# A change to a kernel

A Trainium2 kernel in raw Bass. Each change is traced through the code before it is run; then its result is given, and at the end why.

## The inputs

From the reference program:

~~~python
kernel_name = 'mk_gnn_resnorm_d4_gnn_r16_31a1ea'
~~~

The reference program's inputs, by name, type and shape:

~~~text
x: float32 [3125, 64]
src: int32 [103125]
dst: int32 [103125]
edge_attr_16: float32 [103125, 16]
edge_type_16: int32 [103125]
edge_type_4: int32 [103125]
edge_weight1: float32 [103125, 1]
L0_gnn_We: float32 [16, 64]
L0_gnn_be: float32 [64]
L0_gnn_W1: float32 [64, 64]
L0_gnn_b1: float32 [64]
L0_gnn_W2: float32 [64, 64]
L0_gnn_b2: float32 [64]
L1_gnn_We1: float32 [64, 128]
L1_gnn_as_e1: float32 [8, 16]
L1_gnn_ad_e1: float32 [8, 16]
L1_gnn_b_e1: float32 [128]
L1_gnn_bn1_g: float32 [128]
L1_gnn_bn1_b: float32 [128]
L1_gnn_We2: float32 [128, 256]
L1_gnn_as_e2: float32 [8, 32]
L1_gnn_ad_e2: float32 [8, 32]
L1_gnn_b_e2: float32 [32]
L1_gnn_Wd1: float32 [32, 128]
L1_gnn_as_d1: float32 [8, 16]
L1_gnn_ad_d1: float32 [8, 16]
L1_gnn_b_d1: float32 [128]
L1_gnn_bn2_g: float32 [128]
L1_gnn_bn2_b: float32 [128]
L1_gnn_Wd2: float32 [128, 512]
L1_gnn_as_d2: float32 [8, 64]
L1_gnn_ad_d2: float32 [8, 64]
L1_gnn_b_d2: float32 [64]
L2_gnn_W: float32 [4, 64, 64]
L2_gnn_b: float32 [4, 64]
L2_gnn_w_ih: float32 [192, 64]
L2_gnn_w_hh: float32 [192, 64]
L2_gnn_b_ih: float32 [192]
L2_gnn_b_hh: float32 [192]
L3_gnn_weight: float32 [16, 64, 64]
~~~

## The kernel

This version passes the check below. Parts that the changes do not touch are left out, as marked.

~~~python
from contextlib import ExitStack
import concourse.bass as bass
from concourse import mybir
ALU = mybir.AluOpType
ACT = mybir.ActivationFunctionType
# ... lines 6 to 15 stand in the diff
K = 13
NG = NT // K
R = 8 * K
BIG = 1.0e30
CHP = [(c, min(512, NP - c)) for c in range(0, NP, 512)]
CHUNKS = [(0, 4), (4, 4), (8, 4), (12, 1)]
NC_ = len(CHUNKS)
class Sig:
    def __init__(self, sem, step=1):
        self.sem, self.step, self.sent, self.taken = sem, step, 0, 0
    def one(self):
        self.sent += self.step
        return self.sem, self.step
    def now(self):
        return self.sem, self.sent
    def next(self):
        self.taken += self.step
        return self.sem, self.taken
def build(nc, I, out):
    with ExitStack() as ctx:
        ctx.enter_context(nc.allow_non_contiguous_dma(reason="bias columns"))
        v, a, t, g, s = nc.vector, nc.scalar, nc.tensor, nc.gpsimd, nc.sync
        def sb(name, shape, dt=F32):
            return ctx.enter_context(nc.sbuf_tensor(name, shape, dt))
        def sig(name):
            return Sig(ctx.enter_context(nc.semaphore(name)))
        def dsig(name):
            return Sig(ctx.enter_context(nc.semaphore(name)), 16)
        def dram(name, shape, dt=F32):
            return nc.dram_tensor(name, shape, dt).ap()
        ps = [ctx.enter_context(nc.psum_tensor(f"ps{i}", [128, 512], F32)) for i in range(8)]
        V, A, T = sig("dve_done"), sig("act_done"), sig("pe_done")
        t2v, t2a, a2v = sig("pe_for_dve"), sig("pe_for_act"), sig("act_for_dve")
        const = sig("pool_consts")
        ident = sb("ident", [128, 128])
        iota = sb("iota", [128, 128])
        ones = sb("ones", [1, 128])
        srcT = sb("srcT_s", [128, NT], I32)
        dstT = sb("dstT_s", [128, NT], I32)
        rel = sb("rel", [128, NT])
        ns = sb("ns", [SP, SL])
        ne = sb("ne", [SP, SL])
        first = sb("first", [SP, 1], I32)
        start = sb("start", [128, NB], I32)
        xn = sb("xn", [128, NB, D])
        pool = sb("pool", [128, NP + 1600 + 17150])
        xT = pool[:, 0:NP]
        wl = pool[:, NP:NP + 1600]
        arena = pool[:, NP + 1600:NP + 18750]
# ... lines 65 to 77 stand in the diff
        hmT = cst[0:8, 32:32 + R]
        hx = {16: cst[0:8, 160:288], 32: cst[0:8, 288:544], 64: cst[0:8, 544:1056]}
        sel = {32: cst[:, 1056:1088], 64: cst[:, 1088:1152]}
        small = sb("small", [128, 256])
        nsx = sb("nsx", [R, 2, 129])
        pnx = sb("pnx", [R, 2, 128])
        eqf = sb("eqf", [R, 2, 128])
# ... lines 85 to 88 left out
        lm = sb("lm", [R, 16])
        cf = sb("cf", [8, 2, K + 1])
        rrow = sb("rrow", [8, K])
        gxs = sb("gxs", [8, 2, K])
        gex = sb("gex", [128, 2, 4, K])
        junk = sb("junk", [R, K])
        cfc = sb("cfc", [R, 1])
# ... lines 96 to 101 stand in the diff
        cb = arena[0:SP, 3000:3016]
        ws = arena[0:SP, 8000:8000 + SL]
        sf, sa_, sb_ = (arena[0:SP, 5000 + SL * j:5000 + SL * (j + 1)] for j in range(3))
        wv = wsT[:, :].rearrange("p (q c) -> p c q", c=7)
# ... lines 106 to 111 stand in the diff
        def barrier():
            for e in (v, a, t, g, s):
                for x in (V, A, T):
                    if x.sent:
                        e.wait_ge(*x.now())
                for x in (t2v, t2a, a2v):
                    if x.sent:
                        e.wait_ge(*x.now())
# ... lines 120 to 122 left out
        def vector_scan(dst, src, back, init):
            v.wait_ge(*V.now())
            if back:
                v.tensor_tensor_scan(out=rv(dst), data0=rv(ne[:, :]), data1=rv(src), initial=init,
                                     op0=ALU.mult, op1=ALU.add).then_inc(*V.one())
            else:
                v.tensor_tensor_scan(out=dst, data0=ns[:, :], data1=src, initial=init,
                                     op0=ALU.mult, op1=ALU.add).then_inc(*V.one())
        def vector_carry(ends, back):
# ... lines 132 to 140 left out
            if back:
                v.tensor_tensor_scan(out=rv(cr[:, 0:SP - 1]), data0=rv(frow[0:1, 1, 1:SP]), data1=rv(er[:, 1:SP]),
                                     initial=0.0, op0=ALU.mult, op1=ALU.add).then_inc(*V.one())
            else:
                v.tensor_tensor_scan(out=cr[:, 1:SP], data0=frow[0:1, 0, 0:SP - 1], data1=er[:, 0:SP - 1],
                                     initial=0.0, op0=ALU.mult, op1=ALU.add).then_inc(*V.one())
# ... lines 147 to 150 left out
        def vector_prep():
# ... lines 152 to 190 left out
            v.tensor_tensor(out=ws, in0=sb_, in1=sf, op=ALU.mult).then_inc(*V.one())
# ... lines 192 to 194 left out
            for c0, m in ((0, 4), (4, 3)):
                v.wait_ge(*t2v.next())
                v.tensor_copy(wv[:, c0:c0 + m, :],
                              ps[c0 // 4][:, 0:SP * m].rearrange("p (c q) -> p c q", q=SP)).then_inc(*V.one())
            v.wait_ge(trow_in.sem, 16)
            v.tensor_tensor(out=whole, in0=ti[:, 0, :], in1=ti[:, 1, :], op=ALU.is_equal).then_inc(*V.one())
            v.wait_ge(*V.now())
            v.tensor_tensor(out=cont, in0=ti[:, 0, :], in1=ti[:, 2, :], op=ALU.is_equal).then_inc(*V.one())
            for o in (cont, whole):
                v.wait_ge(*V.now())
# ... lines 205 to 210 stand in the diff
            for i, (lo, hi) in enumerate(HALVES):
                mm = t.matmul(ps[i][:, 0:hi - lo], ones[0:1, 0:128], brow[:, lo:hi], start=True, stop=True)
            mm.then_inc(*t2v.one())
            t.wait_ge(*mark["cb"])
            for k in range(2):
                mm = t.transpose(ps[2][0:8, SP * k:SP * (k + 1)], cb[:, 8 * k:8 * k + 8], ident[0:SP, 0:SP])
            mm.then_inc(*t2v.one())
            cmp_, cr = small[0:SP, 248:249], small[0:1, SP:2 * SP]
            for back in (False, True):
                t.wait_ge(*mark["ends", back])
                t.transpose(ps[5][0:1, 0:SP], cmp_, ident[0:SP, 0:SP]).then_inc(*t2v.one())
                t.wait_ge(*mark["carried", back])
                t.transpose(ps[6][0:SP, 0:1], cr, ident[0:1, 0:1]).then_inc(*t2v.one())
            t.wait_ge(*mark["ws"])
            for c0, m in ((0, 4), (4, 3)):
                for c in range(c0, c0 + m):
                    mm = t.transpose(ps[c0 // 4][:, SP * (c - c0):SP * (c - c0) + SP],
                                     ws[:, 128 * c:128 * c + 128], ident[0:SP, 0:SP])
                mm.then_inc(*t2v.one())
        def gpsimd_prep():
            g.memset(ident[:, :], 0.0).then_inc(*const.one())
            g.iota(iota[:, :], [[1, 128]], base=0, channel_multiplier=0,
                   allow_small_or_imprecise_dtypes=True).then_inc(*const.one())
# ... lines 234 to 239 stand in the diff
            s.dma_start(cst[:, :], I["cst"][:, :]).then_inc(*lists.one())
            s.dma_start(dstS, I["dstS"][:, :]).then_inc(*lists.one())
            s.dma_start(xn[:, :, :], I["x"].rearrange("(b p) f -> p b f", p=128)).then_inc(*lists.one())
            s.dma_start(xT[0:D, :], I["xT"][:, :]).then_inc(*lists.one())
            s.dma_start(srcS, I["srcS"][:, :]).then_inc(*srcs_in.one())
            s.dma_start(ti.rearrange("h a t -> h (a t)"),
                        I["trow"].rearrange("a t -> (a t)").partition_broadcast(8)).then_inc(*trow_in.one())
            s.wait_ge(*mark["zeros"])
            s.dma_start(edge_d.rearrange("(p j) h -> p (j h)", p=128),
# ... lines 249 to 256 stand in the diff
            _, vals = nc.values_load_multi_w_load_instructions(
                dstT[0:1, s0:s0 + n], engines=[mybir.EngineType.DVE], min_val=0, max_val=N,
                skip_runtime_bounds_check_because="dstT is clamped to 0..N when it is loaded")
            return vals[gi * K - s0:gi * K - s0 + K]
        def vector_add_windows(gi, FA, o, added):
            regs = vector_windows(gi)
            for c, (k0, m) in enumerate(CHUNKS):
                bk = (NC_ * gi + c) % 6
                v.wait_ge(o["mm"].sem, NC_ * gi + c + 1)
                for i in range(m):
# ... lines 267 to 270 left out
                    add = v.tensor_tensor(out=win, in0=win, in1=ps[bk][0:FA, 128 * i:128 * i + 128], op=ALU.add)
                    add.then_inc(*(added.one() if i == m - 1 else V.one()))
        def gpsimd_gather(table, idx, gb, arrived, o):
            for gi in range(NG):
                b = gi % 2
                if gi >= 2:
                    g.wait_ge(o["mm"].sem, NC_ * (gi - 1))
                for k in range(K):
                    c = gi * K + k
                    g.indirect_dma_start(
                        out=gb[b][:, k, :], out_offset=None, in_=table,
                        in_offset=bass.IndirectOffsetOnAxis(ap=idx[:, c:c + 1], axis=0)).then_inc(*arrived[b].one())
# ... lines 283 to 285 left out
                v.wait_ge(o["mm"].sem, NC_ * (gi - 1))
# ... lines 287 to 289 left out
        def tensor_products(gi, msg, oh, FA, o, added):
            b = gi % 2
            for c, (k0, m) in enumerate(CHUNKS):
# ... lines 293 to 295 left out
                for i in range(m):
                    mm = t.matmul(ps[u % 6][0:FA, 128 * i:128 * i + 128], msg[:, k0 + i, :], oh[b][:, k0 + i, :],
# ... lines 298 to 340 left out
        def tensor_to_T():
            t.wait_ge(*mark["normed"])
            for j, b0 in enumerate(range(0, NB, 4)):
# ... lines 344 to 346 left out
                for b in range(b0, b0 + nb):
                    mm = t.transpose(ps[j % 4][0:D, 128 * (b - b0):128 * (b - b0) + 128], xn[:, b, :], ident[:, :])
# ... lines 349 to 356 left out
        def tensor_add_transposed(src):
            for j, b0 in enumerate(range(0, NB, 8)):
                nb = min(8, NB - b0)
                for b in range(b0, b0 + nb):
                    mm = t.transpose(ps[j % 4][:, D * (b - b0):D * (b - b0) + D], src[0:D, 128 * b:128 * b + 128],
                                     ident[0:D, 0:D])
                mm.then_inc(*t2v.one())
# ... lines 364 to 373 left out
        eam = sig("l0_edge_mm")
        o_m = 2 * K * 64 + 2 * K * 128
        mb = [arena[:, o_m + j * K * 65:o_m + (j + 1) * K * 65].rearrange("p (k f) -> p k f", f=65) for j in range(2)]
        o_e = o_m + 2 * K * 65
        ea = [arena[0:17, o_e + j * K * 128:o_e + (j + 1) * K * 128] for j in range(2)]
        deg, cum, onz = acc[64:65, 0:NP], xT[64:65, :], arena[64:65, 0:NP]
        gb0, oh0 = pass_buffers(64)
        o_l0, added_l0, arrived_l0 = pass_signals("l0")
        def vector_l0():
            v.wait_ge(*V.now())
            for j in range(2):
                v.memset(mb[j][:, :, 64:65], 1.0).then_inc(*V.one())
            mark["l0_ready"] = V.now()
            for gi in range(NG):
                b = gi % 2
                vector_onehot(gi, oh0, o_l0)
# ... lines 390 to 393 left out
                v.tensor_tensor(out=gb0[b][:, 0:8, :], in0=gb0[b][:, 0:8, :],
                                in1=ps[6][:, :].rearrange("p (k f) -> p k f", f=64), op=ALU.add).then_inc(*V.one())
                v.tensor_tensor(out=gb0[b][:, 8:K, :], in0=gb0[b][:, 8:K, :],
# ... lines 397 to 402 stand in the diff
        def scalar_l0():
            a.wait_ge(*mark["l0_ready"])
            for gi in range(NG):
                b = gi % 2
                if gi >= 2:
                    a.wait_ge(o_l0["mm"].sem, NC_ * (gi - 1))
                a.wait_ge(*mark["l0_pre", gi])
                a.activation(mb[b][:, :, 0:64], gb0[b], ACT.Relu).then_inc(*o_l0["msg"].one())
        def tensor_l0():
            t.wait_ge(*w0.now())
            for gi in range(NG):
# ... lines 414 to 417 left out
                for k in range(K):
                    mm = t.matmul(ps[6 + k // 8][:, 64 * (k % 8):64 * (k % 8) + 64], ea[b][:, 128 * k:128 * k + 128],
                                  We, start=True, stop=True)
                mm.then_inc(*eam.one())
# ... lines 422 to 424 left out
        def sync_l0():
            s.dma_start(We[0:16, :], I["L0_gnn_We"][:, :]).then_inc(*w0.one())
            s.dma_start(We[16:17, :], I["L0_gnn_be"].unsqueeze(0)).then_inc(*w0.one())
            s.dma_start(W1, I["L0_gnn_W1"][:, :]).then_inc(*w0.one())
            s.dma_start(W2, I["L0_gnn_W2"][:, :]).then_inc(*w0.one())
            s.dma_start(b1, I["L0_gnn_b1"].unsqueeze(1)).then_inc(*w0.one())
            s.dma_start(b2, I["L0_gnn_b2"].unsqueeze(0)).then_inc(*w0.one())
            s.wait_ge(*mark["l0_ready"])
            s.wait_ge(*zeroed.now())
            for gi in range(NG):
                b = gi % 2
# ... lines 436 to 441 stand in the diff
            gpsimd_gather(I["x"], srcT, gb0, arrived_l0, o_l0)
        vector_l0()
        scalar_l0()
# ... lines 445 to 447 left out
        def vector_l0_end():
# ... lines 449 to 451 left out
            v.tensor_tensor_scan(out=cum, data0=onz, data1=deg, initial=0.0, op0=ALU.mult,
                                 op1=ALU.add).then_inc(*V.one())
            v.wait_ge(*V.now())
            v.tensor_tensor(out=cum, in0=cum, in1=deg, op=ALU.subtract).then_inc(*V.one())
            mark["cum"] = V.now()
# ... lines 457 to 462 stand in the diff
                v.tensor_tensor(out=xn[:, b0:b0 + nb, :], in0=xn[:, b0:b0 + nb, :],
                                in1=ps[2 + j % 2][:, 0:D * nb].rearrange("p (b f) -> p b f", f=D),
                                op=ALU.add).then_inc(*V.one())
                mark["mlp", j] = V.now()
        def scalar_l0_end():
            for i, (c, w) in enumerate(CHP):
                a.wait_ge(*t2a.next())
                a.activation(xT[0:D, c:c + w], ps[i % 2][0:D, 0:w], ACT.Gelu, bias=b1).then_inc(*A.one())
                mark["gelu", i] = A.now()
        def tensor_l0_end():
            t.wait_ge(*mark["cum"])
            for b in range(NB):
                mm = t.matmul(ps[7][:, b:b + 1], cum[:, 128 * b:128 * b + 128], onz[:, 0:1], start=True, stop=True)
            mm.then_inc(*t2v.one())
            t.wait_ge(*mark["start"])
            for i, (c, w) in enumerate(CHP):
                if i >= 2:
                    t.wait_ge(*mark["gelu", i - 2])
                t.matmul(ps[i % 2][0:D, 0:w], W1, acc[0:D, c:c + w], start=True, stop=True).then_inc(*t2a.one())
            t.wait_ge(*mark["gelu", len(CHP) - 1])
            for j, b0 in enumerate(range(0, NB, 8)):
# ... lines 484 to 486 left out
                for b in range(b0, b0 + nb):
                    o = ps[2 + j % 2][:, D * (b - b0):D * (b - b0) + D]
                    t.matmul(o, xT[0:D, 128 * b:128 * b + 128], W2, start=True, stop=False)
                    mm = t.matmul(o, ones[0:1, 0:128], b2, start=False, stop=True)
# ... lines 491 to 506 left out
        def gat(name, kin, C, W_in, as_in, ad_in, dst):
# ... lines 508 to 608 left out
            def tensor_table():
                t.wait_ge(gat_w.sem, w0_ + 48)
                t.wait_ge(*mark["wa"])
                for b in range(NB):
                    mm = t.matmul(ps[4][:, 16 * b:16 * b + 16], xT[0:kin, 128 * b:128 * b + 128], wa,
# ... lines 614 to 623 left out
                for n in range(16):
# ... lines 625 to 627 left out
                    for c in range(c0, c0 + m):
                        mm = t.transpose(ps[n % 4][:, SP * (c - c0):SP * (c - c0) + SP],
                                         ed[:, 128 * c:128 * c + 128, h], ident[0:SP, 0:SP])
                    mm.then_inc(*(t2a if n % 2 else t2v).one())
                for n in range(12, 16):
                    t.wait_ge(*mark["sd", n])
            def gpsimd_table():
# ... lines 635 to 638 left out
                for b in range(NB):
                    rows = min(128, N - 128 * b)
                    g.indirect_dma_start(
                        out=edge_d, out_offset=bass.IndirectOffsetOnAxis(ap=start[0:rows, b:b + 1], axis=0),
                        in_=sdn[0:rows, b, :], in_offset=None).then_inc(*gat_sc.one())
# ... lines 644 to 649 stand in the diff
            scalar_table()
            tensor_table()
            sync_table()
# ... lines 653 to 662 left out
            def vector_flags(gi):
# ... lines 664 to 666 left out
                v.tensor_tensor(out=nsx[:, b, 0:128], in0=dr[:, b, 1:129], in1=dr[:, b, 0:128],
                                op=ALU.is_equal).then_inc(*V.one())
# ... lines 669 to 673 left out
            def vector_chain(gi):
# ... lines 675 to 680 left out
                r0 = rrow[:, :]
# ... lines 682 to 801 left out
            def tensor_chain(gi):
                b = gi % 2
                r0 = rrow[:, :]
# ... lines 805 to 814 left out
                for j in range(2):
                    mm = t.matmul(ps[7][0:8, 16 * j:16 * j + K], lm[:, 8 * j:8 * j + 8], kmask, start=True, stop=True)
# ... lines 817 to 823 left out
                for i in range(na):
                    mm = t.matmul(ps[7][:, 128 + 16 * i:128 + 16 * i + K], hx[C][:, 128 * i:128 * i + 128],
# ... lines 826 to 830 left out
            def tensor_tile(gi, k):
                tile, b3 = gi * K + k, gi % 3
                fb, db, do = banks(tile)
                if k == 0:
                    t.wait_ge(*wready.next())
                ring = 6 if na < 4 else 2
                if tile >= ring:
                    t.wait_ge(tile_add.sem, ta0 + tile - ring + 1)
# ... lines 839 to 844 left out
            def tensor_pass():
                for gi in range(NG + 1):
                    chain = tensor_chain(gi) if gi < NG else iter(())
                    for k in range(K):
                        next(chain, 0)
                        if gi:
                            tensor_tile(gi - 1, k)
            def gpsimd_pass():
# ... lines 853 to 858 stand in the diff
                        g.wait_ge(tile_mm.sem, tm0 + K * (gi - 2))
                    for k in range(K):
                        c = gi * K + k
# ... lines 862 to 867 stand in the diff
                for gi in range(NG):
                    b = gi % 2
                    if gi >= 2:
                        s.wait_ge(sd_used.sem, su0 + gi - 1)
                        s.wait_ge(*mark["flags", gi - 2])
                    s.dma_start(dr[:, b, :], I["dstR"][gi, :, :]).then_inc(*lists_g[b].one())
                    s.dma_start(sdl[:, b, :], sdt_d[:, R * gi:R * gi + R]).then_inc(*lists_g[b].one())
            for gi in range(NG):
                mark["logit", gi] = (logit.sem, logit.sent + gi + 1)
                mark["flags", gi] = (leaky.sem, leaky.sent + gi + 1)
# ... lines 878 to 883 left out
            def vector_divide():
                v.wait_ge(*tile_add.now())
                v.tensor_scalar(accD[:, 0:NP], accD[:, 0:NP], 1e-16, None, ALU.add).then_inc(*V.one())
# ... lines 887 to 905 left out
            def tensor_divide():
# ... lines 907 to 918 left out
                for j, (c, w_) in enumerate(CHP):
                    if j >= 2:
                        t.wait_ge(*mark["mean", j - 2])
                    for i in range(na):
                        mm = t.matmul(ps[4 + j % 2][0:C, 0:w_], sel[C], acc4[:, i, c:c + w_], start=(i == 0),
# ... lines 924 to 934 left out
        def batchnorm(b_in, g_in, bb_in):
# ... lines 936 to 941 left out
            def vector_bn():
# ... lines 943 to 966 left out
                v.tensor_tensor(out=p[:, 5:6], in0=p[:, 5:6], in1=p[:, 1:2], op=ALU.mult).then_inc(*V.one())
                v.memset(xT[:, N:NP], 0.0).then_inc(*V.one())
# ... lines 969 to 976 left out
            barrier()
        L = "L1_gnn_"
        gat("a", 64, 16, I[L + "We1"], I[L + "as_e1"], I[L + "ad_e1"], None)
        batchnorm(I[L + "b_e1"], I[L + "bn1_g"], I[L + "bn1_b"])
        gat("b", 128, 32, I[L + "We2"], I[L + "as_e2"], I[L + "ad_e2"], (xT, I[L + "b_e2"]))
        gat("c", 32, 16, I[L + "Wd1"], I[L + "as_d1"], I[L + "ad_d1"], None)
        batchnorm(I[L + "b_d1"], I[L + "bn2_g"], I[L + "bn2_b"])
        gat("d", 128, 64, I[L + "Wd2"], I[L + "as_d2"], I[L + "ad_d2"], (xT, I[L + "b_d2"]))
        vector_add_transposed()
# ... lines 986 to 1015 stand in the diff
            return [arena[:, j * width:(j + 1) * width] for j in range(4)]
        def bank_of(b, i, per):
            return 4 + (per * b + i) % 4
        def vector_block(b, width, per, base):
            hb, j = block_buffers(width), b % 4
            for i, c in enumerate(range(0, width, 512)):
                if (b + i) % 2:
                    v.wait_ge(*t2v.next())
                    if b >= 4:
                        v.wait_ge(tb4[j].sem, base[j] + 16 * (b // 4))
                    w = min(512, width - c)
                    v.tensor_copy(hb[j][:, c:c + w], ps[bank_of(b, i, per)][:, 0:w]).then_inc(*V.one())
                    mark["blk", b, i] = V.now()
        def scalar_block(b, width, per, base):
            hb, j = block_buffers(width), b % 4
            for i, c in enumerate(range(0, width, 512)):
                if not (b + i) % 2:
                    a.wait_ge(*t2a.next())
                    if b >= 4:
                        a.wait_ge(tb4[j].sem, base[j] + 16 * (b // 4))
                    w = min(512, width - c)
                    a.activation(hb[j][:, c:c + w], ps[bank_of(b, i, per)][:, 0:w], ACT.Copy).then_inc(*A.one())
                    mark["blk", b, i] = A.now()
        def tensor_block(b, wts, kin, width, per):
            for i, c in enumerate(range(0, width, 512)):
                w = min(512, width - c)
                n = per * b + i
                if n >= 4:
                    t.wait_ge(*mark["blk", (n - 4) // per, (n - 4) % per])
                t.matmul(ps[bank_of(b, i, per)][:, 0:w], xT[0:kin, 128 * b:128 * b + 128], wts[:, c:c + w], start=True,
                         stop=True).then_inc(*(t2v if (b + i) % 2 else t2a).one())
        def sync_block(b, tb, width, per):
            for i in range(per):
                s.wait_ge(*mark["blk", b, i])
            s.dma_start(tb[128 * b:128 * b + 128, :], block_buffers(width)[b % 4]).then_inc(*tb4[b % 4].one())
# ... lines 1051 to 1083 left out
        def tensor_gate(i):
# ... lines 1085 to 1090 left out
            for q, o in ((0, prz[0:D, 0:w]), (1, prz[0:D, 256:256 + w])):
                t.matmul(o, wih[:, 64 * q:64 * q + 64], x, start=True, stop=False)
                mm = t.matmul(o, whh[:, 64 * q:64 * q + 64], h, start=False, stop=True)
# ... lines 1094 to 1096 left out
        def table_stage(tb, wts, kin, width, per):
            base = [x.sent for x in tb4]
            for b in range(NB):
                vector_block(b, width, per, base)
            for b in range(NB):
                scalar_block(b, width, per, base)
            for b in range(NB):
                tensor_block(b, wts, kin, width, per)
            for b in range(NB):
                sync_block(b, tb, width, per)
# ... lines 1107 to 1134 left out
        def edge_pass(name, tb, idx, weigh):
            gb, oh = pass_buffers(D)
            o, added, arrived = pass_signals(name)
            vector_step_pass(o, added, arrived, oh, gb, weigh)
            tensor_step_pass(o, added, arrived, oh, gb, weigh)
            for x in tb4:
# ... lines 1141 to 1159 stand in the diff
                    tensor_gate(i + 1)
# ... lines 1161 to 1182 stand in the diff
        norm_and_transpose()
        barrier()
        w3 = wl[0:D, 0:1024]
        w3_in = dsig("w3_in")
        s.dma_start(w3, I["L3_W"][:, :]).then_inc(*w3_in.one())
        t.wait_ge(*w3_in.now())
        tb = dram("t3", (NP, 1024))
        table_stage(tb, w3, D, 1024, 2)
        barrier()
        edge_pass("l3", tb, idx16, True)
        v.tensor_scalar(acc[0:D, 0:NP], acc[0:D, 0:NP], 0.0, None, ALU.max).then_inc(*V.one())
# ... lines 1194 to 1204 left out
def kernel(**inputs):
# ... lines 1206 to 1210 left out
    arr = {}
    def pad(v, n, fill=0):
        return np.concatenate([v, np.full((n - v.shape[0],) + v.shape[1:], fill, v.dtype)])
# ... lines 1214 to 1227 left out
        cst[f // c, o + f] = 1
    f = np.arange(128)
    cst[f, 1056 + f % 32] = 1
# ... lines 1231 to 1236 stand in the diff
    d = np.concatenate([np.full(1, -1, a["dst"].dtype), pad(a["dst"], SP * SL + 1, N)])
    arr["dstS"] = np.stack([d[p * SL:p * SL + SL + 2] for p in range(SP)])
    arr["srcS"] = pad(a["src"], SP * SL).reshape(SP, SL)
    arr["x"] = pad(a["x"], NP)
    arr["xT"] = arr["x"].T
    ea = pad(a["edge_attr_16"], NT * 128).T
    arr["eaT"] = np.concatenate([ea, np.ones((1, NT * 128), ea.dtype)])
# ... lines 1244 to 1252 left out
    arr = {"i_" + k: np.ascontiguousarray(v) for k, v in arr.items()}
# ... lines 1254 to 1259 left out
~~~

## The check

Each version is built for the chip and then run in the instruction-level simulator with its race detector on. The run must end, and the outputs must be finite and agree with the reference within bounds. A version can fail by a data race, a semaphore race, a deadlock, NaN or inf, wrong values, a read of memory that it has not written, or a refusal by the build. The simulator fills memory that was never written with NaN and refuses most reads of bytes that still belong to an earlier tile.

## Change 1, to the kernel above

~~~diff
--- before.py
+++ after.py
@@ -6,10 +6,13 @@
 AX = mybir.AxisListType.X
 F32 = mybir.dt.float32
 I32 = mybir.dt.int32
+BF16 = mybir.dt.bfloat16
 N, E, D = 3125, 103125, 64
 NB = 25
 NP = NB * 128
 ACW = NP + 128
+NS = 31
+HALF = 50
 NT = 806
 NTP = 812
 SP, SL = 116, 896
@@ -65,13 +68,14 @@
         ACC = sb("ACC", [128, 8 * SL + 8 * NTP])
         acc4 = ACC[:, 0:4 * ACW].rearrange("p (i n) -> p i n", i=4)
         acc = acc4[:, 0, :]
-        accD = sb("accD", [8, ACW])
+        accw = sb("accD", [128, ACW])
+        accD = accw[0:8, :]
         wsT = sb("wsT", [128, NTP])
         sdn = sb("sdn", [128, NB, 8])
         ssn = sb("ssn", [128, NB, 8])
-        idx4 = acc4[:, 1, 0:NT].bitcast(I32)
-        idx16 = acc4[:, 1, NT:2 * NT].bitcast(I32)
-        ew = acc4[:, 1, 2 * NT:3 * NT]
+        gates = acc4[0:D, 1, 0:1536]
+        idx16 = acc4[:, 1, 1536:1536 + NT].bitcast(I32)
+        ew = acc4[:, 1, 1536 + NT:1536 + 2 * NT]
         trow = sb("trow_s", [8, 3, NT])
         cst = sb("cst_s", [128, 1216])
         hmask, kmask = cst[0:R, 0:8], cst[0:R, 8:8 + K]
@@ -96,6 +100,10 @@
         onec = sb("onec", [128, 1])
         cfl = sb("cfl", [SP, 2])
         frow = sb("frow", [8, 2, SP])
+        node = sb("node", [128, NB], I32)
+        relS = sb("relS", [128, NS + 1])
+        winS = sb("winS", [1, NS + 1], I32)
+        first2 = sb("first2", [128, NB], I32)
         dstS = arena[0:SP, 0:SL + 2].bitcast(I32)
         srcS = arena[0:SP, 4000:4000 + SL].bitcast(I32)
         brow = arena[0:1, 2000:2000 + NT]
@@ -106,6 +114,24 @@
         ti = trow[:, :, :].bitcast(I32)
         cont, whole = trow[:, 0, :], trow[:, 1, :]
         edge_d = dram("edge_d", (SP * SL, 8))
+        cnt_d = dram("cnt_d", (NS << 21, 1), BF16)
+        cnt4 = cnt_d.rearrange("(b p j c) o -> b p (j c o)", b=NS, p=128, c=128)
+        key_d = dram("key_d", (SP, SL))
+        flag_d = dram("flag_d", (4096, 1))
+        cidx = arena[:, 10100:10100 + NT].bitcast(I32)
+        cmul = arena[:, 10910:10910 + NT]
+        cval = arena[:, 11720:11720 + 403].bitcast(BF16)
+        keyT = arena[:, 12130:12130 + NT]
+        et4 = arena[:, 12940:12940 + NT].bitcast(I32)
+        ctmp = arena[:, 13750:13750 + NT].bitcast(I32)
+        ctil = arena[:, 14560:14560 + NT].bitcast(I32)
+        et4S = arena[0:SP, 15370:15370 + SL].bitcast(I32)
+        krow = [arena[:, 12940 + j * 1664:12940 + (j + 1) * 1664] for j in range(2)]
+        zero = arena[:, 16270:17070].bitcast(BF16)
+        types_in, key_out = dsig("types_in"), dsig("key_out")
+        krow_in = [dsig("krow0_in"), dsig("krow1_in")]
+        filled, flag0, flagged, counted = dsig("cnt_filled"), dsig("flag_zeroed"), dsig("flagged"), dsig("counted")
+        counted_ready = sig("counts_ready")
         lists, srcs_in, trow_in = dsig("lists_in"), dsig("srcS_in"), dsig("trow_in")
         zeroed = dsig("edge_d_zeroed")
         mark = {}
@@ -205,6 +231,70 @@
                 v.tensor_scalar(o, o, -1.0, BIG, ALU.add, ALU.mult).then_inc(*V.one())
             v.tensor_copy(acc[0:D, 0:NP], xT[0:D, :]).then_inc(*V.one())
             v.wait_ge(*const.now())
+        def vector_keys():
+            v.wait_ge(types_in.sem, 32)
+            d3 = dstS[:, 1:SL + 1].rearrange("p (c e) -> p c e", e=128)
+            k3 = sf.rearrange("p (c e) -> p c e", e=128)
+            v.tensor_tensor(out=k3, in0=d3, in1=d3[:, :, 0:1].to_broadcast([SP, 7, 128]),
+                            op=ALU.subtract).then_inc(*V.one())
+            v.scalar_tensor_tensor(out=sa_, in0=srcS, scalar=4.0, in1=et4S, op0=ALU.mult,
+                                   op1=ALU.add).then_inc(*V.one())
+            v.wait_ge(*V.now())
+            v.scalar_tensor_tensor(out=sf, in0=sf, scalar=12800.0, in1=sa_, op0=ALU.mult,
+                                   op1=ALU.add).then_inc(*V.one())
+            mark["keys"] = V.now()
+            v.scalar_tensor_tensor(out=keyT, in0=srcT[:, :], scalar=4.0, in1=et4, op0=ALU.mult,
+                                   op1=ALU.add).then_inc(*V.one())
+            v.wait_ge(*V.now())
+            v.scalar_tensor_tensor(out=keyT, in0=rel[:, :], scalar=12800.0, in1=keyT, op0=ALU.mult,
+                                   op1=ALU.add).then_inc(*V.one())
+            v.tensor_scalar(cidx, srcT[:, :], 7, None, ALU.logical_shift_right).then_inc(*V.one())
+            v.wait_ge(*V.now())
+            v.scalar_tensor_tensor(out=cidx, in0=et4, scalar=25.0, in1=cidx, op0=ALU.mult,
+                                   op1=ALU.add).then_inc(*V.one())
+            v.tensor_scalar(ctmp, srcT[:, :], 127, 7, ALU.bitwise_and, ALU.logical_shift_left).then_inc(*V.one())
+            v.wait_ge(*V.now())
+            v.tensor_tensor(out=cidx, in0=cidx, in1=ctmp, op=ALU.bitwise_or).then_inc(*V.one())
+            v.wait_ge(*V.now())
+            v.tensor_scalar(cidx, cidx, 7, None, ALU.logical_shift_left).then_inc(*V.one())
+            v.tensor_tensor(out=ctil, in0=ctil, in1=dstT[:, :], op=ALU.add).then_inc(*V.one())
+            v.wait_ge(*V.now())
+            v.tensor_scalar(ctmp, ctil, 127, None, ALU.bitwise_and).then_inc(*V.one())
+            v.tensor_scalar(ctil, ctil, 7, 21, ALU.logical_shift_right, ALU.logical_shift_left).then_inc(*V.one())
+            v.wait_ge(*V.now())
+            v.tensor_tensor(out=cidx, in0=cidx, in1=ctmp, op=ALU.bitwise_or).then_inc(*V.one())
+            v.wait_ge(*V.now())
+            v.tensor_tensor(out=cidx, in0=cidx, in1=ctil, op=ALU.bitwise_or).then_inc(*V.one())
+            v.memset(zero, 0.0).then_inc(*V.one())
+            mark["cidx"] = V.now()
+        def sync_keys():
+            s.dma_start(et4, I["et4T"][:, :]).then_inc(*types_in.one())
+            s.dma_start(et4S, I["et4S"][:, :]).then_inc(*types_in.one())
+            s.wait_ge(*mark["keys"])
+            s.dma_start(key_d, sf).then_inc(*key_out.one())
+            s.wait_ge(*mark["zeros"])
+            s.dma_start(flag_d.rearrange("(p j) o -> p (j o)", p=128), ACC[:, 0:32]).then_inc(*flag0.one())
+        def vector_multiplicity(gi):
+            b = gi % 2
+            v.wait_ge(krow_in[b].sem, 16 * (gi // 2 + 1))
+            for k in range(K):
+                c = gi * K + k
+                v.scalar_tensor_tensor(out=small[:, 128:256], in0=krow[b][:, 128 * k:128 * k + 128],
+                                       scalar=keyT[:, c:c + 1], in1=onec[:, 0:1].to_broadcast([128, 128]),
+                                       op0=ALU.is_equal, op1=ALU.mult, accum_out=cmul[:, c:c + 1]).then_inc(*V.one())
+            mark["cmul", gi] = V.now()
+        def sync_multiplicity(gi):
+            b = gi % 2
+            if gi == 0:
+                s.wait_ge(*key_out.now())
+                s.wait_ge(*mark["cidx"])
+            if gi >= 2:
+                s.wait_ge(*mark["cmul", gi - 2])
+            row = key_d.rearrange("p j -> (p j)")[gi * K * 128:(gi + 1) * K * 128]
+            s.dma_start(krow[b], row.partition_broadcast(128)).then_inc(*krow_in[b].one())
+            if gi % 2 == 0:
+                s.dma_start(cnt4[gi // 2][:, 0:2 * HALF * 128].rearrange("p (r c) -> p r c", r=8),
+                            zero.unsqueeze(1).to_broadcast([128, 8, 1600])).then_inc(*filled.one())
         def tensor_prep():
             t.wait_ge(*const.now())
             t.wait_ge(*mark["brow"])
@@ -234,6 +324,8 @@
             g.wait_ge(*const.now())
             g.affine_select(out=ident[:, :], in_=ident[:, :], compare_op=ALU.not_equal, fill=1.0,
                             base=0, pattern=[[-1, 128]], channel_multiplier=1).then_inc(*const.one())
+            g.iota(ctil, [[1, NT]], base=0, channel_multiplier=0).then_inc(*const.one())
+            g.iota(node[:, :], [[128, NB]], base=0, channel_multiplier=1).then_inc(*const.one())
         def sync_prep():
             s.dma_start(srcT[:, :], I["srcT"][:, :]).then_inc(*lists.one())
             s.dma_start(dstT[:, :], I["dstT"][:, :]).then_inc(*lists.one())
@@ -249,8 +341,10 @@
                         ACC[:, 8 * SL:8 * SL + NTP * 8]).then_inc(*zeroed.one())
         gpsimd_prep()
         vector_prep()
+        vector_keys()
         tensor_prep()
         sync_prep()
+        sync_keys()
         def vector_windows(gi):
             s0 = gi * K // 4 * 4
             n = min(16, NT - s0)
@@ -397,6 +491,7 @@
                                 in1=ps[7][:, 0:64 * (K - 8)].rearrange("p (k f) -> p k f", f=64),
                                 op=ALU.add).then_inc(*V.one())
                 mark["l0_pre", gi] = V.now()
+                vector_multiplicity(gi)
                 if gi:
                     vector_add_windows(gi - 1, 65, o_l0, added_l0)
             vector_add_windows(NG - 1, 65, o_l0, added_l0)
@@ -436,6 +531,7 @@
                 if gi >= 2:
                     s.wait_ge(eam.sem, gi - 1)
                 s.dma_start(ea[b], I["eaT"][:, gi * K * 128:(gi + 1) * K * 128]).then_inc(*ea_in[b].one())
+                sync_multiplicity(gi)
         def gpsimd_l0():
             g.wait_ge(*lists.now())
             g.wait_ge(*mark["l0_ready"])
@@ -457,6 +553,12 @@
             v.wait_ge(*t2v.next())
             v.tensor_copy(start[:, :], ps[7][:, 0:NB]).then_inc(*V.one())
             mark["start"] = V.now()
+            v.wait_ge(*V.now())
+            v.tensor_scalar(first2[:, :], start[:, :], 7, None, ALU.logical_shift_right).then_inc(*V.one())
+            v.tensor_copy(cval, cmul).then_inc(*counted_ready.one())
+            v.wait_ge(*V.now())
+            v.tensor_tensor(out=node[:, :], in0=node[:, :], in1=first2[:, :], op=ALU.add).then_inc(*V.one())
+            mark["fslot"] = V.now()
             for j, b0 in enumerate(range(0, NB, 8)):
                 nb = min(8, NB - b0)
                 v.wait_ge(*t2v.next())
@@ -644,6 +746,16 @@
                 g.indirect_dma_start(out=ini, out_offset=None, in_=dtb,
                                      in_offset=bass.IndirectOffsetOnAxis(ap=first[:, 0:1], axis=0)
                                      ).then_inc(*gat_sc.one())
+                if name != "a":
+                    return
+                g.wait_ge(*flag0.now())
+                g.wait_ge(*mark["fslot"])
+                for b in range(NB):
+                    g.indirect_dma_start(
+                        out=flag_d, out_offset=bass.IndirectOffsetOnAxis(ap=node[:, b:b + 1], axis=0),
+                        in_=onec[:, 0:1], in_offset=None).then_inc(*flagged.one())
+                g.wait_ge(*counted_ready.now())
+                g.wait_ge(*filled.now())
             mark["sd_pe"] = (t2v.sem, t2v.sent + 1 + NB // 2 + 8)
             mark["sd_pe_a"] = (t2a.sem, t2a.sent + (NB + 1) // 2 + 8)
             vector_table()
@@ -853,6 +965,9 @@
                 for j in range(4):
                     g.wait_ge(*tab[j].now())
                 g.wait_ge(*mark["sums_zero"])
+                stage = "abcd".index(name)
+                if stage == 3:
+                    g.wait_ge(*counted.now())
                 for gi in range(NG):
                     b3 = gi % 3
                     if gi >= 3:
@@ -862,6 +977,12 @@
                         g.indirect_dma_start(
                             out=gb[b3][:, k, :], out_offset=None, in_=ht,
                             in_offset=bass.IndirectOffsetOnAxis(ap=srcT[:, c:c + 1], axis=0)).then_inc(*gat_g[b3].one())
+                    if stage < 3:
+                        u = stage * NG + gi
+                        for c in range(u * 13 // 3, (u + 1) * 13 // 3):
+                            g.indirect_dma_start(
+                                out=cnt_d, out_offset=bass.IndirectOffsetOnAxis(ap=cidx[:, c:c + 1], axis=0),
+                                in_=cval[:, c:c + 1], in_offset=None).then_inc(*counted.one())
             def sync_pass():
                 s.wait_ge(*gat_sd.now())
                 s.wait_ge(*mark["sums_zero"])
@@ -986,30 +1107,65 @@
         tensor_add_transposed(xT)
         norm_and_transpose()
         barrier()
-        idx_in, w2 = dsig("idx_in"), dsig("w2_in")
-        for dst_, src_ in ((ew, "ewT"), (idx4, "et4T"), (idx16, "et16T")):
+        idx_in, w2, flag_in = dsig("idx_in"), dsig("w2_in"), dsig("flag_in")
+        for dst_, src_ in ((ew, "ewT"), (idx16, "et16T")):
             s.dma_start(dst_, I[src_][:, :]).then_inc(*idx_in.one())
         wc = wl[0:D + 1, 0:256]
         wih, whh = wl[0:D, 256:448], wl[0:D, 448:640]
         bih, bhh, brz = wl[0:D, 640:643], wl[0:D, 643:646], wl[0:D, 646:648]
-        r_, z_, n_ = (arena[0:D, 4200 + 512 * j:4200 + 512 * (j + 1)].rearrange("p (a c) -> p a c", a=2)
-                      for j in range(3))
+        r_, z_, n_ = (gates[:, 512 * j:512 * (j + 1)].rearrange("p (a c) -> p a c", a=2) for j in range(3))
         NCOL = (NB + 1) // 2
-        s.dma_start(wc[0:D, :], I["L2_W"][:, :]).then_inc(*w2.one())
-        s.dma_start(wc[D:D + 1, :], I["L2_gnn_b"].rearrange("t e -> (t e)").unsqueeze(0)).then_inc(*w2.one())
-        s.dma_start(wih, I["L2_wih"][:, :]).then_inc(*w2.one())
-        s.dma_start(whh, I["L2_whh"][:, :]).then_inc(*w2.one())
-        s.dma_start(bih, I["L2_bih"][:, :]).then_inc(*w2.one())
-        s.dma_start(bhh, I["L2_bhh"][:, :]).then_inc(*w2.one())
-        v.wait_ge(*idx_in.now())
-        v.scalar_tensor_tensor(out=idx4, in0=srcT[:, :], scalar=4.0, in1=idx4, op0=ALU.mult,
-                               op1=ALU.add).then_inc(*V.one())
-        v.scalar_tensor_tensor(out=idx16, in0=srcT[:, :], scalar=16.0, in1=idx16, op0=ALU.mult,
-                               op1=ALU.add).then_inc(*V.one())
-        v.wait_ge(*w2.now())
-        v.memset(xT[D:D + 1, :], 1.0).then_inc(*V.one())
-        v.tensor_tensor(out=brz, in0=bih[:, 0:2], in1=bhh[:, 0:2], op=ALU.add).then_inc(*V.one())
-        mark["w2"] = V.now()
+        frs, nrow, orow = (arena[0:1, 4096 * j:4096 * (j + 1)] for j in range(3))
+        table = arena[:, 0:9600].bitcast(BF16).rearrange("p (b t k f) -> p b t k f", t=4, k=3, f=D)
+        rest = [arena[:, 9600 + 256 * j:9856 + 256 * j] for j in range(2)]
+        hot = [arena[:, 10112 + 128 * j:10240 + 128 * j] for j in range(2)]
+        ysum = [arena[:, 10368 + 64 * j:10432 + 64 * j] for j in range(2)]
+        ring = [x.bitcast(BF16).rearrange("p (j c) -> p j c", c=128) for x in (
+            arena[:, 10550:13750], arena[:, 13750:16950], ACC[:, 2 * ACW:2 * ACW + 3200],
+            ACC[:, 2 * ACW + 3200:2 * ACW + 6400], accw[:, 0:3200])]
+        NR = len(ring)
+        cnt_in = [dsig(f"cnt{j}_in") for j in range(NR)]
+        half_mm, y_sum, merge_mm, win_add = sig("half_mm"), sig("slot_sum"), sig("merge_mm"), sig("window_add")
+        def sync_l2_prep():
+            s.dma_start(wc[0:D, :], I["L2_W"][:, :]).then_inc(*w2.one())
+            s.dma_start(wc[D:D + 1, :], I["L2_gnn_b"].rearrange("t e -> (t e)").unsqueeze(0)).then_inc(*w2.one())
+            s.dma_start(wih, I["L2_wih"][:, :]).then_inc(*w2.one())
+            s.dma_start(whh, I["L2_whh"][:, :]).then_inc(*w2.one())
+            s.dma_start(bih, I["L2_bih"][:, :]).then_inc(*w2.one())
+            s.dma_start(bhh, I["L2_bhh"][:, :]).then_inc(*w2.one())
+            s.wait_ge(*flagged.now())
+            s.dma_start(frs, flag_d.rearrange("s o -> o s")).then_inc(*flag_in.one())
+        def vector_l2_prep():
+            v.wait_ge(*idx_in.now())
+            v.scalar_tensor_tensor(out=idx16, in0=srcT[:, :], scalar=16.0, in1=idx16, op0=ALU.mult,
+                                   op1=ALU.add).then_inc(*V.one())
+            v.wait_ge(*w2.now())
+            v.memset(xT[D:D + 1, :], 1.0).then_inc(*V.one())
+            v.tensor_tensor(out=brz, in0=bih[:, 0:2], in1=bhh[:, 0:2], op=ALU.add).then_inc(*V.one())
+            v.memset(orow, 1.0).then_inc(*V.one())
+            v.wait_ge(*flag_in.now())
+            v.wait_ge(*V.now())
+            v.tensor_tensor_scan(out=nrow, data0=orow, data1=frs, initial=-1.0, op0=ALU.mult,
+                                 op1=ALU.add).then_inc(*V.one())
+            v.wait_ge(*V.now())
+            v.tensor_copy(winS[:, 0:NS], nrow.rearrange("o (b c) -> o b c", c=128)[:, 0:NS, 0]).then_inc(*V.one())
+            mark["nrow"] = V.now()
+            v.wait_ge(*t2v.next())
+            v.tensor_copy(relS[:, 0:NS], ps[7][:, 0:NS]).then_inc(*V.one())
+            v.wait_ge(*V.now())
+            v.tensor_tensor(out=relS[:, 0:NS], in0=relS[:, 0:NS], in1=ps[6][:, 0:NS], op=ALU.subtract).then_inc(*V.one())
+            mark["relS"] = V.now()
+        def tensor_l2_prep():
+            t.wait_ge(*mark["nrow"])
+            for b in range(NS):
+                t.matmul(ps[7][:, b:b + 1], nrow[:, 128 * b:128 * b + 128], orow[:, 0:1], start=True, stop=True)
+            mm = t.matmul(ps[6][:, 0:NS], ones[0:1, 0:128], nrow.rearrange("o (b c) -> o b c", c=128)[:, 0:NS, 0],
+                          start=True, stop=True)
+            mm.then_inc(*t2v.one())
+            t.wait_ge(*mark["relS"])
+        sync_l2_prep()
+        vector_l2_prep()
+        tensor_l2_prep()
         barrier()
         tb4 = [dsig(f"table_out{j}") for j in range(4)]
         def block_buffers(width):
@@ -1141,19 +1297,112 @@
                 g.wait_ge(*x.now())
             g.wait_ge(*mark["step_ready"])
             gpsimd_gather(tb.rearrange("n (t e) -> (n t) e", e=D), idx, gb, arrived, o)
-        def vector_gates(last, base):
+        row_mm, row_high, row_rest = sig("row_mm"), sig("row_high"), sig("row_rest")
+        row_mid, row_low = sig("row_mid"), sig("row_low")
+        def tensor_row(r0, b):
+            if b >= 4:
+                t.wait_ge(row_rest.sem, r0 + b - 3)
+            t.matmul(ps[4 + b % 4][:, 0:256], xT[0:D + 1, 128 * b:128 * b + 128], wc, start=True,
+                     stop=True).then_inc(*row_mm.one())
+        def scalar_row_high(r0, b):
+            a.wait_ge(row_mm.sem, r0 + b + 1)
+            a.activation(table[:, b, :, 0, :], ps[4 + b % 4][:, 0:256].rearrange("p (t f) -> p t f", f=D),
+                         ACT.Copy).then_inc(*row_high.one())
+        def vector_row_rest(r0, b):
+            if b >= 2:
+                v.wait_ge(row_low.sem, r0 + b - 1)
+            v.wait_ge(row_high.sem, r0 + b + 1)
+            v.tensor_tensor(out=rest[b % 2].rearrange("p (t f) -> p t f", f=D),
+                            in0=ps[4 + b % 4][:, 0:256].rearrange("p (t f) -> p t f", f=D),
+                            in1=table[:, b, :, 0, :], op=ALU.subtract).then_inc(*row_rest.one())
+        def scalar_row_mid(r0, b):
+            a.wait_ge(row_rest.sem, r0 + b + 1)
+            a.activation(table[:, b, :, 1, :], rest[b % 2].rearrange("p (t f) -> p t f", f=D),
+                         ACT.Copy).then_inc(*row_mid.one())
+        def vector_row_low(r0, b):
+            v.wait_ge(row_mid.sem, r0 + b + 1)
+            v.tensor_tensor(out=table[:, b, :, 2, :], in0=rest[b % 2].rearrange("p (t f) -> p t f", f=D),
+                            in1=table[:, b, :, 1, :], op=ALU.subtract).then_inc(*row_low.one())
+        def sync_counts(stp):
+            if stp == 0:
+                s.wait_ge(*counted.now())
+            for q in range(2 * NS):
+                u = 2 * NS * stp + q
+                if u >= NR:
+                    s.wait_ge(half_mm.sem, u - NR + 1)
+                s.dma_start(ring[u % NR],
+                            cnt4[q // 2][:, (q % 2) * HALF * 128:(q % 2 + 1) * HALF * 128].rearrange(
+                                "p (j c) -> p j c", c=128)).then_inc(*cnt_in[u % NR].one())
+        def tensor_merge(stp, b):
+            m = NS * stp + b
+            t.wait_ge(y_sum.sem, m + 1)
+            if b >= 2:
+                t.wait_ge(win_add.sem, m - 1)
+            t.matmul(ps[2 + b % 2][0:D, 0:128], ysum[b % 2], hot[b % 2], start=True, stop=True).then_inc(*merge_mm.one())
+        def tensor_counts(stp):
+            t.wait_ge(row_low.sem, NB * (stp + 1))
+            for b in range(NS):
+                if b >= 2:
+                    t.wait_ge(y_sum.sem, NS * stp + b - 1)
+                for h in range(2):
+                    u = 2 * (NS * stp + b) + h
+                    t.wait_ge(cnt_in[u % NR].sem, 16 * (u // NR + 1))
+                    for i in range(HALF):
+                        j = HALF * h + i
+                        mm = t.matmul(ps[b % 2][:, 0:192], ring[u % NR][:, i, :],
+                                      table[:, j % NB, j // NB, :, :].rearrange("p k f -> p (k f)"),
+                                      start=(j == 0), stop=(j == 2 * HALF - 1))
+                    mm.then_inc(*half_mm.one())
+                    if h == 0 and b:
+                        tensor_merge(stp, b - 1)
+            tensor_merge(stp, NS - 1)
+        def vector_window(stp, b, reg):
+            v.wait_ge(merge_mm.sem, NS * stp + b + 1)
+            if win_add.sent:
+                v.wait_ge(*win_add.now())
+            w = acc[0:D, bass.ds(reg, 128)]
+            v.tensor_tensor(out=w, in0=w, in1=ps[2 + b % 2][0:D, 0:128], op=ALU.add).then_inc(*win_add.one())
+        def vector_counts(stp):
+            v.memset(acc[0:D, :], 0.0).then_inc(*V.one())
+            v.wait_ge(*V.now())
+            for b in range(NS + 1):
+                if b < NS:
+                    if b >= 2:
+                        v.wait_ge(merge_mm.sem, NS * stp + b - 1)
+                    v.tensor_tensor(out=hot[b % 2], in0=iota[:, :], in1=relS[:, b:b + 1].to_broadcast([128, 128]),
+                                    op=ALU.is_equal).then_inc(*V.one())
+                    v.wait_ge(half_mm.sem, 2 * (NS * stp + b + 1))
+                    v.tensor_reduce(out=ysum[b % 2], in_=ps[b % 2][:, 0:192].rearrange("p (k f) -> p f k", k=3),
+                                    axis=AX, op=ALU.add).then_inc(*y_sum.one())
+                if b % 16 == 1:
+                    n = min(16, NS - b + 1)
+                    _, regs = nc.values_load_multi_w_load_instructions(
+                        winS[0:1, b - 1:b - 1 + n], engines=[mybir.EngineType.DVE], min_val=0, max_val=NP,
+                        skip_runtime_bounds_check_because="node numbers of slots, counted up from 0")
+                if b:
+                    vector_window(stp, b - 1, regs[(b - 1) % 16])
+            mark["sums"] = win_add.now()
+        def vector_gates(last, r0):
             for i in range(NCOL):
                 vector_gate(i)
                 if not last:
+                    for b in range(max(2 * i - 2, 0), min(2 * i, NB)):
+                        vector_row_low(r0, b)
                     for b in range(2 * i, min(2 * i + 2, NB)):
-                        vector_block(b, 256, 1, base)
-        def scalar_gates(last, base):
+                        vector_row_rest(r0, b)
+            if not last:
+                for b in range(2 * NCOL - 2, NB):
+                    vector_row_low(r0, b)
+        def scalar_gates(last, r0):
             for i in range(NCOL):
                 scalar_gate(i)
                 if not last:
                     for b in range(2 * i, min(2 * i + 2, NB)):
-                        scalar_block(b, 256, 1, base)
-        def tensor_gates(last):
+                        scalar_row_high(r0, b)
+                    for b in range(2 * i, min(2 * i + 2, NB)):
+                        scalar_row_mid(r0, b)
+        def tensor_gates(last, r0):
+            t.wait_ge(*mark["sums"])
             tensor_gate(0)
             for i in range(NCOL):
                 if i + 1 < NCOL:
@@ -1161,22 +1410,31 @@
                 if not last:
                     t.wait_ge(*mark["h", i])
                     for b in range(2 * i, min(2 * i + 2, NB)):
-                        tensor_block(b, wc, D + 1, 256, 1)
-        tb = dram("t2_0", (NP, 256))
-        table_stage(tb, wc, D + 1, 256, 1)
+                        tensor_row(r0, b)
+        def vector_first_table():
+            for b in range(NB + 1):
+                if b:
+                    vector_row_low(0, b - 1)
+                if b < NB:
+                    vector_row_rest(0, b)
+        def scalar_first_table():
+            for b in range(NB):
+                scalar_row_high(0, b)
+                scalar_row_mid(0, b)
+        def tensor_first_table():
+            for b in range(NB):
+                tensor_row(0, b)
+        vector_first_table()
+        scalar_first_table()
+        tensor_first_table()
         for stp in range(5):
-            barrier()
-            edge_pass(f"s{stp}", tb, idx4, False)
-            barrier()
-            last = stp == 4
-            base = [x.sent for x in tb4]
-            vector_gates(last, base)
-            scalar_gates(last, base)
-            tensor_gates(last)
-            if not last:
-                tb = dram(f"t2_{stp + 1}", (NP, 256))
-                for b in range(NB):
-                    sync_block(b, tb, 256, 1)
+            last, r0 = stp == 4, NB * (stp + 1)
+            vector_counts(stp)
+            tensor_counts(stp)
+            sync_counts(stp)
+            vector_gates(last, r0)
+            scalar_gates(last, r0)
+            tensor_gates(last, r0)
         barrier()
         vector_add_transposed()
         tensor_add_transposed(xT)
@@ -1231,6 +1489,7 @@
     cst[f, 1088 + f % 64] = 1
     arr["cst"] = cst
     arr["dstT"] = lay_t(a["dst"], N)
+    arr["et4S"] = pad(a["edge_type_4"], SP * SL).reshape(SP, SL)
     arr["et4T"] = lay_t(a["edge_type_4"])
     arr["et16T"] = lay_t(a["edge_type_16"])
     arr["ewT"] = lay_t(a["edge_weight1"][:, 0])
~~~

### Trace

1. Hunks in order.
- Header: adds BF16, NS=31, HALF=50.
- Buffers: `accD` becomes rows 0:8 of a 128-row `accw`. `idx4` goes, `gates` comes, and `idx16`/`ew` move within acc4 plane 1.
- Small tensors `node`, `relS`, `winS`, `first2`.
- DRAM `cnt_d`, `key_d`, `flag_d`; arena slices from column 10100 up; semaphores `types_in`, `key_out`, `krow_in`, `filled`, `flag0`, `flagged`, `counted`, `counted_ready`.
- `vector_keys`, `sync_keys`, `vector_multiplicity`, `sync_multiplicity`.
- Two gpsimd iotas, and calls in prep and in layer 0.
- Layer 0 end: `first2`, `cval`, `node`.
- Table "a": flag scatters. Passes a to c: count scatters.
- Layer 2: `frs/nrow/orow`, bf16 `table`, a 5-slot `ring`, PSUM banks 0 to 7, row/half/merge signals; the per-step edge pass is replaced.
- Host: `et4S`.

2. Space. `accD` with 8 rows already reserved its bytes on all partitions, so widening it adds nothing. The new small tensors add 100+128+128+100 bytes per partition. Growth is small.

3. Layer 0 arena. Pass buffers: 2·13·64 + 2·13·128 = 4992. `mb` adds 1690, giving 6682; `ea` adds 3328, giving 10010. `cidx` starts at 10100. `krow` covers 12940..16268, over `et4`, `ctmp`, `ctil` and `et4S`. Does a krow load overwrite them too early? `s.wait_ge(*mark["cidx"])` follows the last reads of all four. `zero` is 16270..17070, inside 17150. Clear.

4. Index arithmetic. `cidx` = tile<<21 | (src&127)<<14 | (et·25+src>>7)<<7 | slot&127. The third field is at most 99 and fits 7 bits. The slot is dst + column, at most 3125+805 = 3930, below 31·128 = 3968. The large values are built only by shifts and ORs, which are exact on raw bits; the Trainium skill's DVE scalar-operand page says so. Keys stay near 128·12800 = 1.6M, below 2^24. No fault here.

5. Fill. Even gi 0..60 gives 31 fills of 8·1600 = 12800 elements per partition, equal to 2·50·128. The last krow slice ends at 62·1664 = 103168, below 103936. The gpsimd queue waits on `filled` before any count scatter. Repeated indices within one scatter carry the same multiplicity. Sound.

6. `flag_d` zeroing. Source: `s.dma_start(flag_d.rearrange("(p j) o -> p (j o)", p=128), ACC[:, 0:32])`. What does ACC[:, 0:32] hold at that time? `acc` is `acc4[:, 0, :]`, so ACC columns 0..3327. The end of `vector_prep` issues `v.tensor_copy(acc[0:D, 0:NP], xT[0:D, :]).then_inc(*V.one())`. That writes ACC[0:64, 0:3200].
`sync_keys` first does `s.wait_ge(*mark["keys"])`. That mark is V.now() after three further increments in `vector_keys`, so it is above the copy's count. The later wait on `mark["zeros"]` cannot move the read back in time. The DMA therefore reads xT values on partitions 0..63, and flag_d[0..2047] receives features instead of zeros. The `edge_d` zero fill uses columns from 8·SL = 7168 on, which this copy does not touch.

7. The same read against later writers. Who next writes ACC[0:65, 0:32]? `vector_add_windows(0, 65, ...)` does `tensor_tensor(out=win, in0=win, ...)`; the window line is not printed, but acc is the layer-0 accumulator, read as `acc[0:D, c:c + w]` and `acc[64:65]` afterwards. The first windows start at the lowest destination nodes and are 128 columns wide, so they cover columns 0..31.
Does any wait place the flag DMA's completion before this? `flag0` appears in one wait only: `g.wait_ge(*flag0.now())` in the table of gat "a", on gpsimd, long after layer 0. `barrier` waits on V, A, T, t2v, t2a and a2v only.
Vector does wait on `krow_in`, whose DMA SP issues after the flag DMA. Does that order them? The Trainium skill's DMA page says completion is not FIFO per issuing engine and that only the full semaphore count shows that all data has landed. `krow_in[0] >= 16` says nothing about `flag0`. `zeroed`, `key_out`, `ea_in` and `eam` belong to other work. The DMA read of ACC and the DVE write of acc stay unordered.

8. Consequence of step 6 if no race were reported. Gpsimd writes ones only at the `node` slots. `frs` is loaded and `tensor_tensor_scan(... initial=-1.0 ...)` sums features into `nrow`. `winS` then gets rounded, possibly negative sums as window starts, and in the lower slot blocks `relS` is off the integer grid so `hot` rarely matches there. The result would be wrong sums or windows outside acc.

9. Survival of `cidx` and `cval` through gat a to c: arena 10100..12123. The gat buffer lines are left out, so nothing is concluded.

10. Layer 2 layout. `table` 0..9600, `rest` to 10112, `hot` to 10368, `ysum` to 10496, ring from 10550 to 16950. ACC ring: 6656..13056 of 13664; `gates`, `idx16` and `ew` end at plane offset 3148 of 3328. `frs/nrow/orow` end at 12288 and lie under table and ring, but the barrier after `tensor_l2_prep` comes before either is written. Disjoint where it must be.

11. Count loop. b=0: bank 0, two halves, `half_mm` 2; vector reduces after `half_mm >= 2`. b=2 reuses bank 0 after `y_sum >= 1`. The merge for b=2 waits `win_add >= m-1` = 1 on bank 2. Last b=30: merge after `y_sum` 31, window after merge 31. Ring u=5 reloads after `half_mm >= 1`. The next step's first product waits `row_low >= 50`. There is no cycle.

12. Row loop. Tensor b=4 waits `row_rest >= r0+1`. Vector low waits for scalar mid by exact counts, and `rest` slot b=2 waits `row_low >= r0+1`. In `vector_gates`, lows of the previous pair precede the next rests, so nothing blocks.

13. Ranking. The unordered pair of step 7 exists on every schedule and is met in layer 0. The corrupted flags of step 6 act only in layer 2. A race on ACC columns 0..31 between the `flag_d` DMA read and the first window adds is forecast. If the detector credits queue order, wrong values or a bad window follow.

Verdict before the run: it fails with a data race (chance of passing: 6 in 100).

### Result

The version failed with a data race.

~~~text
RaceCondition: Single-core race (core 0)
WRITE(pool) without proper synchronization with prior op READ(pool) that updates key_out to 16, but this WRITE only waited on key_out >= 0. The prior op is SDMA packets on HWDGE queue of SP (qSPDynamicHW) engines 0,1,2,3 (#11 on engine 0).
Prior Instruction I-192 :  SP DMACopy wait:S[dve_done]>=46 out=[dt.float32@key_d_set:[[896, 116], [1, 896]]] in=[dt.float32@pool_set+9800:[[21950, 116], [1, 896]]] queue=qSPDynamicHW mode=Copy oob_is_err=True cce_op=AluOpType.bypass single_packet=False ant_dge_precooked=True  update:S[key_out]+=16
Current Instruction I-196 : DVE Memset wait:S[dve_done]>=59 out=[dt.float32@pool_set+9856:[[21950, 128], [65, 13]]] mode=Const constant=1065353216  update:S[dve_done]++1
~~~

## Trying a fix

The message pairs instruction I-192, the SP copy of `sf` into `key_d` that raises `key_out`, with I-196, a DVE memset. Pool offset 9800 is 4800 + 5000, the start of `sf`; 9856 is 4800 + 4992 + 64, column 64 of `mb[0]`. So the memset of ones in `vector_l0` writes inside the 896 columns that the copy reads. The change's `s.dma_start(key_d, sf)` set this off: only SP waits on `key_out`, and `dve_done` shows nothing about that read. Vector must wait on `key_out` before its first write there; `l0_ready` then orders the others. The same slip is step 7's flag read of `ACC`, which step 6 also finds nonzero. It needs the columns from `8 * SL` that feed `edge_d`'s zeros, and a wait on `flag0` beside `zeroed`.

~~~diff
--- before.py
+++ after.py
@@ -274,5 +274,6 @@
             s.dma_start(key_d, sf).then_inc(*key_out.one())
             s.wait_ge(*mark["zeros"])
-            s.dma_start(flag_d.rearrange("(p j) o -> p (j o)", p=128), ACC[:, 0:32]).then_inc(*flag0.one())
+            s.dma_start(flag_d.rearrange("(p j) o -> p (j o)", p=128),
+                        ACC[:, 8 * SL:8 * SL + 32]).then_inc(*flag0.one())
         def vector_multiplicity(gi):
             b = gi % 2
@@ -475,4 +476,5 @@
         o_l0, added_l0, arrived_l0 = pass_signals("l0")
         def vector_l0():
+            v.wait_ge(*key_out.now())
             v.wait_ge(*V.now())
             for j in range(2):
@@ -527,4 +529,5 @@
             s.wait_ge(*mark["l0_ready"])
             s.wait_ge(*zeroed.now())
+            s.wait_ge(*flag0.now())
             for gi in range(NG):
                 b = gi % 2
~~~

`sync_keys` is called before `vector_l0`, so `key_out.now()` is 16 and its DMA depends on no later Vector work: no cycle. The flag copy now reads 32 columns of the zeros already sent to `edge_d`, away from `acc`, and ends before the edge loads. No space is added. The risk left is a second fault behind this one, in the gat arena or in layer 2, where buffer lines are left out. Chance of passing: 72 in 100.

The patched version failed with a data race.

~~~text
RaceCondition: Single-core race (core 0)
WRITE(small) without proper synchronization with prior op WRITE(small) which is DVE instruction #65, but this WRITE is only synchronized with DVE instructions through #61.
Prior Instruction I-205 : DVE TensorScalarPtr wait:S[krow0_in]>=16 out=[dt.float32@small_set+128:[[256, 128], [1, 128]], dt.float32@pool_set+15710:[[21950, 128], [1, 1]]] in=[dt.float32@pool_set+17740:[[21950, 128], [1, 128]], dt.float32@pool_set+16930:[[21950, 128], [1, 1]], dt.float32@onec_set:[[1, 128], [0, 128]]] op0=AluOpType.is_equal reverse0=False op1=AluOpType.mult reverse1=False apply_transpose=False is_tensor_scalar_addr=False is_scalar_tensor_tensor=True is_tensor_tensor_scan=False negate_second_output=False  update:S[dve_done]++1
[cut]
~~~

### A second try, on top of the first

The first fault is gone: Vector passes the memset, and another fault shows that the first one hid. The message is cut before its current instruction. Its prior one, I-205, is the first `scalar_tensor_tensor` of `vector_multiplicity`: 15710 is 4800 + 10910, column 0 of `cmul`, and 16930 is 4800 + 12130, column 0 of `keyT`. Each of the K = 13 passes writes its elementwise result to the same `small[:, 128:256]`, with no wait between them. So the next pass, likely the refused one, rewrites those bytes while known to follow only DVE instruction #61, not #65. Queue order on Vector is not credited for two writes. A `V` wait before each pass covers the previous pass and, at k = 0, the group before. Thirteen junk tiles would need more space. The printed reuses of `hot`, `ysum` and `rest` already have such waits.

~~~diff
--- before.py
+++ after.py
@@ -281,4 +281,5 @@
             for k in range(K):
                 c = gi * K + k
+                v.wait_ge(*V.now())
                 v.scalar_tensor_tensor(out=small[:, 128:256], in0=krow[b][:, 128 * k:128 * k + 128],
                                        scalar=keyT[:, c:c + 1], in1=onec[:, 0:1].to_broadcast([128, 128]),
~~~

Every pass raises `V`, and each new wait asks only for Vector instructions already issued, so it closes the write pair and can add no cycle. No count or buffer changes. The `cmul` columns are disjoint. The remaining risk is a fault later in the run: the gat buffers against `cidx` and `cval`, the count scatters, or layer 2, parts of which rest on left-out lines and have not yet been reached. Chance of passing: 70 in 100.

The patched version passed the check.

The run confirms that the message's pairs are gone and the check passes; the patched version was not run on a chip. The added waits cure both by real order. No printed line reads what the compare passes write to `small[:, 128:256]`, so the printed code does not show that the second pair could change a value on a chip. The first try's sentence that step 7's flag read is the same slip goes too far. The flag copy and the first `krow` load each have 128 rows on both sides, the broadcast included, so both spread over the same 16 engines of the SP queue, and within one ring a later packet's write comes after an earlier packet's read. Vector's wait for `krow_in[0]` to reach 16 therefore already ordered that read before the window adds. The `flag_d` hunks were not tested alone, and the zeros in `ACC` from column `8 * SL` rest on left-out lines.

## Why change 1 failed

The deciding rule for the first fault comes from the Trainium skill's DMA page: only the full completion count shows that a DMA has finished. Before the change no DMA read `sf`, so Vector's wait on `V` was enough there. Nothing orders the two on a chip either, so a late read could store 1.0 in place of edge keys and spoil multiplicities. The timing there is not run.

The second fault follows the detector's rule as the run shows it: two DVE writes of the same bytes need a wait between them. The compare passes of `vector_multiplicity`, which the change adds, had none.

The trace in hindsight. The outcome was reached by a wrong cause: step 7 blamed the `flag_d` read of `ACC[:, 0:32]` against the window adds, while the first message names the `sf` read and the `mb` memset, which comes earlier.

Step 3 put `mb` at 4992..6682 but never set it against `sf` at 5000..5896, and closed "Clear." That is false: 13 memset columns overlap. No step looked at the repeated writes of `small[:, 128:256]`, the second fault.

Step 7's conclusion that the flag read and the window adds "stay unordered" is false by the ring order given above, and so is step 13's claim that this pair "exists on every schedule".

The wrong `flag_d` source of step 6 holds by the printed code, but no run tests it alone, and step 7 is right that no wait on `flag0` comes before layer 0. The patched version reads `ACC[:, 8 * SL:8 * SL + 32]` and waits on `flag0` in `sync_l0`. Step 7 rested on an unprinted window line and on assumed low destinations. Step 8's effects are not run.

To carry over. When a change adds a DMA that reads scratch aliased with a later stage's buffers, compute both column ranges and find what orders that read before the next writer, such as a wait on the DMA's own semaphore, or on a later DMA whose writes follow the read in every ring that the read uses, on the writer's engine or through a chain to it. Check also that a scratch output that Vector rewrites in a loop has a wait or an explicit drain between its writes, even when nothing reads it.
